# A change to a kernel

A Trainium2 kernel in raw Bass. Each change is traced through the code before it is run; then its result is given, and at the end why.

## The inputs

From the reference program:

~~~python
kernel_name = 'mk_flamingo_gated_d1_seqx_r4_59b707'
~~~

The reference program's inputs, by name, type and shape:

~~~text
x: float32 [4, 512, 256]
ctx_1024: float32 [4, 512, 256]
g_xattn: float32 [1]
g_ffn: float32 [1]
L0_xattn_wq: float32 [256, 256]
L0_xattn_bq: float32 [256]
L0_xattn_wk: float32 [256, 256]
L0_xattn_bk: float32 [256]
L0_xattn_wv: float32 [256, 256]
L0_xattn_bv: float32 [256]
L0_ffn_Wq: float32 [256, 256]
L0_ffn_Wk_c: float32 [256, 64]
L0_ffn_Wv_c: float32 [256, 64]
L0_ffn_Wk: float32 [64, 256]
L0_ffn_Wv: float32 [64, 256]
L0_ffn_Wo: float32 [256, 256]
L0_ffn_W_shared_in: float32 [256, 1024]
L0_ffn_W_shared_out: float32 [512, 256]
L0_ffn_W1_shared: float32 [256, 1024]
L0_ffn_W2_experts: float32 [8, 512, 256]
L0_ffn_Wg_gate: float32 [256, 2]
L0_ffn_We_gate: float32 [256, 8]
L0_ffn_group_bias: float32 [2]
L0_ffn_expert_bias: float32 [8]
L0_ffn_norm1_w: float32 [256]
L0_ffn_norm2_w: float32 [256]
~~~

## The kernel

This version passes the check below. Parts that the changes do not touch are left out, as marked.

~~~python
from contextlib import ExitStack
import numpy as np
import concourse.bass as bass
from concourse import mybir
F32 = mybir.dt.float32
BF16 = mybir.dt.bfloat16
I32 = mybir.dt.int32
U32 = mybir.dt.uint32
ALU = mybir.AluOpType
ACT = mybir.ActivationFunctionType
AX = mybir.AxisListType
P = 128
HG = 4
NTERM = 6
NPART = 3
MPART = 2
# ... lines 17 to 19 left out
PROB_SLOTS = 3
# ... lines 21 to 26 left out
def flamingo_block(nc, x, ctx_in, g_xattn, g_ffn, wq, bq, wk, bk, wv, bv,
                   f_wq, f_wkc, f_wvc, f_wk, f_wv, f_wo, f_in, f_out, f_w1, f_w2,
                   f_gg, f_ge, f_gb, f_eb, n1, n2, rope, out):
    B, L, D = x.shape
    NH = 16
    DH = D // NH
    TT = L // P
    CT = D // P
    NG = NH // HG
    HID = f_out.shape[0]
    HT = HID // P
    NE = f_w2.shape[0]
    NGRP = f_gg.shape[1]
    EPG = NE // NGRP
    NR = NGRP + NE
    NT = B * TT
    NPAIR = EPG * (EPG - 1) // 2
    NCLS = NGRP * NPAIR
    NSTAGE = 4
    ROW = D + 8
    DC = f_wkc.shape[1]
    STK = NTERM * DH
# ... lines 49 to 55 left out
    VM = DH + 1
# ... lines 57 to 64 left out
    for n in range(NI):
# ... lines 66 to 72 left out
        if n and INST[n - 1][0] == "s":
            HOOKS.setdefault((n, 0, 13), []).append(("fa", INST[n - 1][1]))
            HOOKS.setdefault((n, 1, 12), []).append(("nf", INST[n - 1][1]))
    def kind_of(stage, m):
        return INST[m][0] if stage == "proj" else "fa"
# ... lines 78 to 83 left out
    for u_ in range(NI * UNITS):
# ... lines 85 to 88 left out
        for stage_, m_ in HOOKS.get((n_, g_, s_), []):
            if stage_ in ("proj", "fa"):
                take_stage(stage_, m_)
    SLOT = {key: k for k, key in enumerate(SLOTS)}
    FILLED, EMPTIED, done = {}, {}, {"A": 0, "V": 0}
    for key in SLOTS:
        if key[0] in ("proj", "fa"):
# ... lines 96 to 101 left out
    ORDER = [(0, 1), (0, 2), (0, 3), (1, 3), (1, 2), (3, 2)]
    CLASSES = [(g * EPG + a, g * EPG + b) for g in range(NGRP) for a, b in ORDER]
    RUN = [[], []]
    STARTS = [[], []]
    for c_, lanes in enumerate(CLASSES):
        for lane in range(2):
            if c_ == 0 or CLASSES[c_ - 1][lane] != lanes[lane]:
                STARTS[lane].append(c_)
            RUN[lane].append(len(STARTS[lane]))
    BORDERS = [(6, 0), (6, 1), (3, 0), (1, 1), (5, 0), (2, 1), (9, 0), (4, 1), (11, 0), (7, 1), (8, 1), (10, 1)]
    assert sorted(BORDERS) == sorted((c_, lane) for lane in range(2) for c_ in STARTS[lane][1:])
    COPIES = list(dict.fromkeys(c_ for c_, _ in BORDERS))
    ETILES = []
# ... lines 115 to 142 stand in the diff
    def end_emptied(name, t):
        k = EAT[name, t]
        who = ETILES[k][2]
        return who, sum(w == who for _, _, w in ETILES[:k + 1])
    es = ExitStack()
    with es:
        def sb(name, shape, dt):
            return es.enter_context(nc.sbuf_tensor(name, shape, dt))
        def sem(name):
            return es.enter_context(nc.semaphore(name))
        wT = sb("wT", [P, 3, CT, D], F32)
# ... lines 154 to 156 left out
        fo = sb("fo", [P, CT, D], F32)
        fin = sb("fin", [P, 2, CT, 2 * HID], F32)
        fout = sb("fout", [P, HT, D], F32)
# ... lines 160 to 170 left out
        rank0 = sb("rank0", [P, 1, NGRP, EPG], F32)
        before_ = sb("before", [P, P], F32)
        ones = sb("ones", [P, P], F32)
        upto = sb("upto", [NT * NCLS // 2, 2, NT * NCLS + NCLS], F32)
        tabs = sb("tabs", [P, 6, NCLS], F32)
        tstart = sb("tstart", [P, NT], F32)
        runno = sb("runno", [P, 8], F32)
        xin = [sb(f"xin{i}", [P, TT, D], F32) for i in range(B)]
# ... lines 179 to 181 left out
        hS = sb("hS", [P, NT, HT, P], F32)
        prob = hS[:, 0:12].rearrange("p t c j -> p (t c j)").rearrange("p (s h l) -> p s h l", s=PROB_SLOTS, h=HG)
        sas = hS[:, 12:16].rearrange("p t c j -> p (t c j)").rearrange("p (a t n) -> p a t n", a=2, t=TT)
        sa = [sas[:, i] for i in range(2)]
        nT = sb("nT", [P, CT, L], F32)
        cT = sb("cT", [P, CT, L], F32)
        qk = [sb(f"qk{i}", [P, 2, L], F32) for i in range(2)]
        hT = sb("hT", [P, HT, L], F32)
# ... lines 190 to 195 left out
        srows = mix[:, 0:NT * ROW].rearrange("p (t c) -> p t c", t=NT)
        w2 = sb("w2", [P, HT, NE, D], F32)
# ... lines 198 to 217 left out
        held = hT
        ostage = hT[:].rearrange("p k (u c) -> p (k u) c", u=2)
        hb = [t_.rearrange("p (c j) -> p c j", c=HT) for t_ in th]
# ... lines 221 to 223 left out
        zr = sb("zr", [P, NT, NR], F32)
        ez = sb("ez", [P, NT, NR], F32)
# ... lines 226 to 234 left out
        oh = sb("oh", [P, NT * NCLS + NCLS], F32)
        tmp = sb("tmp", [P, 4 * NT * NCLS], F32)
        totb = sb("totb", [NT * NCLS // 2, 2, P], F32)
# ... lines 238 to 247 left out
        tok = sb("tok", [P, NT], U32)
        ssq = sb("ssq", [P, NT], F32)
        rs = sb("rs", [P, NT], F32)
        ps = es.enter_context(nc.psum_tensor("ps", [P, 8, L], F32))
# ... lines 252 to 254 left out
        scrx = nc.dram_tensor("scrx", [NT * P, D], F32, kind="Internal").ap()
        scrs = nc.dram_tensor("scrs", [NT * P, D], F32, kind="Internal").ap()
        s_w = sem("weights_loaded")
        s_wl = sem("ffn_weights_loaded")
        s_w2 = sem("expert_weights_loaded")
# ... lines 260 to 294 left out
        s_sa = sem("self_attention_ready")
        s_xr = sem("block_normed")
        s_ef = sem("end_tile_full")
        s_ea = sem("end_tile_emptied_by_act")
        s_ev = sem("end_tile_emptied_by_dve")
        s_th = sem("tanh_ready")
        s_zr = sem("router_shifted")
        s_ez = sem("router_exp")
        s_cst = sem("sort_constants_ready")
        s_oh = sem("classes_ready")
        s_tot = sem("class_totals_ready")
        s_plc = sem("places_ready")
        s_run = sem("runs_ready")
        s_scf = sem("rows_scattered")
        s_scx = sem("x1_scattered")
        s_scs = [sem(f"shared_scattered{i}") for i in range(NSTAGE)]
# ... lines 311 to 313 left out
        s_hb = sem("border_tile_copied")
        s_ss = sem("squares_summed")
        s_rs = sem("result_scale_ready")
        s_fin = sem("result_ready")
        s_st = [sem(f"result_stored{i}") for i in range(8)]
# ... lines 319 to 343 left out
        N_CST = 13 + 3 * (len(STARTS[0]) + len(STARTS[1]))
# ... lines 345 to 347 left out
        def _(sp):
            def load_x(b):
                sp.dma_start(xin[b][:], x[b:b + 1].rearrange("b (t p) c -> p (b t) c", p=P)).then_inc(s_ldx[b], 16)
# ... lines 351 to 431 left out
            for n in range(2, NI):
                stack(n)
                if n - 2 < N_LATE:
                    d_, s_ = late[n - 2]
                    sp.dma_start(d_, s_).then_inc(s_wl, 16)
# ... lines 437 to 439 left out
            for e in range(NE):
                sp.dma_start(w2[:, :, e, :], f_w2[e].rearrange("(k p) n -> p k n", p=P)).then_inc(s_w2, 16)
# ... lines 442 to 444 left out
            for b in range(B):
                sp.dma_start(srows[:, b * TT:(b + 1) * TT, :], tiles_of(scrf, b)).then_inc(s_srt[b], 16)
            sp.wait_ge(s_scx, 16 * NT)
            for b in range(B):
                sp.dma_start(xin[b][:], tiles_of(scrx, b)).then_inc(s_sx1, 16)
            for i in range(NSTAGE):
                sp.wait_ge(s_scs[i], 16 * NT // NSTAGE)
            for b in range(B):
                sp.dma_start(src[b], tiles_of(scrs, b)).then_inc(s_ssh, 16)
        @block.gpsimd
        def _(pool):
# ... lines 456 to 509 left out
            def constants():
                cells = NT * NCLS
                half = cells // 2
                pool.memset(before_[:], 1.0).then_inc(s_cst, 1)
                pool.memset(ones[:], 1.0).then_inc(s_cst, 1)
                pool.memset(upto[:], 1.0).then_inc(s_cst, 1)
                pool.wait_ge(s_cst, 3)
                pool.affine_select(out=before_[:], in_=before_[:], compare_op=ALU.is_gt, fill=0.0, base=0,
                                   pattern=[[1, P]], channel_multiplier=-1).then_inc(s_cst, 1)
                for i in range(2):
                    pool.affine_select(out=upto[:, i, 0:cells], in_=upto[:, i, 0:cells], compare_op=ALU.is_gt, fill=0.0,
                                       base=-half * i, pattern=[[1, cells]], channel_multiplier=-1).then_inc(s_cst, 1)
                    pool.affine_select(out=upto[:, i, cells:], in_=upto[:, i, cells:], compare_op=ALU.is_gt, fill=0.0,
                                       base=-half * i, pattern=[[NT, NCLS]], channel_multiplier=-1).then_inc(s_cst, 1)
                pool.iota(tstart[:], pattern=[[P, NT]], base=0, channel_multiplier=0,
                          allow_small_or_imprecise_dtypes=True).then_inc(s_cst, 1)
                pool.iota(runno[:], pattern=[[1, 8]], base=1, channel_multiplier=0,
                          allow_small_or_imprecise_dtypes=True).then_inc(s_cst, 1)
                pool.iota(rows[:, :, D + 4], pattern=[[P, NT]], base=0, channel_multiplier=1,
                          allow_small_or_imprecise_dtypes=True).then_inc(s_cst, 1)
                pool.memset(rows[:, :, D + 5:ROW], 0.0).then_inc(s_cst, 1)
                pool.memset(tabs[:, 0:4, :], 0.0).then_inc(s_cst, 1)
                pool.wait_ge(s_cst, 13)
                for lane in range(2):
                    e = 0
                    for r, c in enumerate(STARTS[lane]):
                        end = STARTS[lane][r + 1] if r + 1 < len(STARTS[lane]) else NCLS
                        pool.memset(tabs[:, lane, c:c + 1], 1.0).then_inc(s_cst, 1)
                        pool.memset(tabs[:, 4 + lane, c:end], float(r + 1)).then_inc(s_cst, 1)
                        pool.memset(tabs[:, 2 + lane, c:c + 1], float(CLASSES[c][lane] - e)).then_inc(s_cst, 1)
                        e = CLASSES[c][lane]
# ... lines 541 to 546 left out
            for n in range(NI):
                for g in range(NG):
                    gi = n * NG + g
                    for s in range(STEPS):
                        if s == AT_HEADS and gi > 0 and group_inst(gi - 1)[0] == "c":
                            add_heads(group_inst(gi - 1)[1], (gi - 1) % NG)
                        for stage, m in HOOKS.get((n, g, s), []):
                            if stage == "stats":
                                stats(m)
                            elif stage == "proj":
                                split(m)
                            elif stage == "fa":
                                row_scale(m, "y")
            row_scale(B - 1, "y")
            def spread(dst, tile, source, done):
                pool.indirect_dma_start(dst[:], bass.IndirectOffsetOnAxis(ap=place[:, tile:tile + 1], axis=0), source, None).then_inc(done, 16)
# ... lines 563 to 587 stand in the diff
        def _(act):
            act.wait_ge(s_ws, 16 * N_SMALL)
            nc.scalar.activation(tg[:], gates[:], ACT.Tanh).then_inc(s_tg, 1)
            def copy_values(gi):
                act.wait_ge(s_pv, TT * (gi + 1))
                if gi:
                    act.wait_ge(s_rf, turned[gi - 1])
                nc.scalar.activation(oT[:], ps[:, 6, :], ACT.Copy).then_inc(s_oc, 1)
            def max_turned(gi):
                act.wait_ge(s_mtf, gi + 1)
                ge(act, s_mrow, (gi - 1) * 16 * MPART)
                nc.scalar.activation(mTs[:, gi % 2, :], slot_bank(("turned", gi))[:, 0:L // 2].bitcast(BF16)[0:MPART * HG, :],
                                     ACT.Copy).then_inc(s_mts, 1)
# ... lines 601 to 605 left out
            def normalise(m, half):
                kind, b = INST[m]
                norm = "x" if kind == "c" else "x1"
                e = 2 * NORMS.index(norm) + b % 2
                act.wait_ge(s_ny[norm], b + 1)
                for tt in (2 * half, 2 * half + 1):
                    last = nc.scalar.activation(src[b][:, tt, :], xin[b][:, tt, :], ACT.Identity,
                                                bias=shift_[:, e, tt:tt + 1], scale=scale_[:, e, tt:tt + 1])
                last.then_inc(s_src, 1)
# ... lines 615 to 617 left out
            def first_part(m, X, key):
                act.wait_ge(s_ta, EMPTIED[key][1])
                ge(act, s_scr[X], m * SCR[X])
                nc.scalar.activation(parts[X][:, 0], qk[X][:], ACT.Copy).then_inc(s_p0[X], 1)
            def second_part(m, X):
                act.wait_ge(s_r0[X], m + 1)
                nc.scalar.activation(parts[X][:, 1], qk[X][:], ACT.Copy).then_inc(s_p1[X], 1)
            def cross_tile(m, t):
                key = ("proj", m, t)
                if t < 2 * CT:
                    nc.scalar.activation((nT, cT)[t // CT][:, t % CT, :], full(key), ACT.Copy).then_inc(s_ta, 1)
                elif t < 8:
                    X, o = divmod(t - 4, 2)
# ... lines 631 to 635 left out
            def self_tile(m, t):
                key = ("proj", m, t)
                if t < CT:
                    nc.scalar.activation(nT[:, t, :], full(key), ACT.Copy).then_inc(s_ta, 1)
                elif t == 4:
                    nc.scalar.activation(cT[:, 0, :], full(key), ACT.Copy).then_inc(s_ta, 1)
                elif t >= 7:
# ... lines 643 to 646 left out
                    nc.scalar.activation(vp[m % 2][:, 2 * h:2 * h + 2, :, 0:DH], v, ACT.Copy).then_inc(s_ta, 1)
# ... lines 648 to 656 left out
            def turned_attention(b):
                for t in range(CT):
                    nc.scalar.activation(nT[:, t, :], full(("fa", b, t)), ACT.Copy).then_inc(s_ta, 1)
# ... lines 660 to 667 left out
            for n in range(NI):
                for g in range(NG):
                    gi = n * NG + g
                    for s in range(STEPS):
# ... lines 672 to 676 left out
                        nc.scalar.activation(prob[:, kt % PROB_SLOTS, s % HG, :], slot_bank(("unit", u)),
                                             ACT.Exp, scale=SC).then_inc(s_exp, 1)
# ... lines 679 to 684 left out
                        for stage, m in HOOKS.get((n, g, s), []):
                            if stage == "norm0":
                                normalise(m, 0)
                            elif stage == "norm1":
                                normalise(m, 1)
                            elif stage == "proj":
                                project(m)
                            elif stage == "second":
                                second_part(m, 1)
                            elif stage == "fa":
                                turned_attention(m)
            copy_values(GROUPS - 1)
            def end_full(name, t):
                act.wait_ge(s_ef, EAT[name, t] + 1)
                return end_bank(name, t)
            def end_turn(name, b):
                for c in range(CT):
                    nc.scalar.activation(xT[b][:, c, :], end_full(f"{name}{b}", c), ACT.Copy).then_inc(s_ea, 1)
            def tanh(k, name, b, p):
# ... lines 704 to 730 stand in the diff
                if j >= 4:
                    act.wait_ge(s_ef, BORDER_USED[COPIES[j - 4]])
                at = act.value_load(btile[0:1, c:c + 1], min_val=0, max_val=NT - 1)
                nc.scalar.activation(hb[j % 4], hS[:, bass.ds(at, 1)].rearrange("p o c j -> p (o c) j"), ACT.Copy).then_inc(s_hb, 1)
        @block.vector
        def _(dve):
            k = [0]
            def mark(ins):
                k[0] += 1
                ins.then_inc(s_dve, 1)
            def settle():
# ... lines 742 to 750 left out
            V.memset(oh[:, NT * NCLS:], 0.0).then_inc(s_ini, 1)
            V.memset(vp[0][:, :, :, DH:VM], 1.0).then_inc(s_ini, 1)
            V.memset(vp[1][:, :, :, DH:VM], 1.0).then_inc(s_ini, 1)
            for e in range(EPG):
                V.memset(rank0[:, :, :, e:e + 1], float(e)).then_inc(s_ini, 1)
            def setup():
# ... lines 757 to 772 left out
                dve.wait_ge(s_ini, 4 + EPG + 1 + 6)
                dve.sem_inc(s_set, 1)
            def statistics(b, kind, t):
                ge(dve, s_ny[kind], b)
                for tt in range(TT):
                    mark(V.bn_stats(bst[:, NORMS.index(kind), tt, :], t[:, tt, :]))
                ready(s_bst[kind])
            def scaled(b, kind, dst, t, w):
                e = 2 * NORMS.index(kind) + b % 2
# ... lines 782 to 846 left out
            def self_output(b):
                for h in range(TT // 2):
                    add_tile(src[b], h, full(("fa", b, CT + h))).then_inc(s_tv, 1)
                dve.wait_ge(s_tv, EMPTIED["fa", b, 3][1])
# ... lines 851 to 868 left out
            def heads_out(gi):
# ... lines 870 to 882 left out
                elif g == NG - 1:
                    dve.sem_inc(s_sa, 1)
# ... lines 885 to 913 left out
            def end_full(name, t):
                dve.wait_ge(s_ef, EAT[name, t] + 1)
                return end_bank(name, t)
            def end_settle(name, t):
                dve.wait_ge(s_ev, end_emptied(name, t)[1])
# ... lines 919 to 921 left out
            def route_logits(b):
                logits = end_full(f"router{b}", 0)[:, 0:TT * 16].rearrange("p (t n) -> p t n", t=TT)[:, :, 0:NR]
                V.tensor_tensor(lg[:, b * TT:(b + 1) * TT, :], logits, gb_bc[:].unsqueeze(1).to_broadcast([P, TT, NR]),
                                ALU.add).then_inc(s_ev, 1)
# ... lines 926 to 933 left out
            def route_group():
                dve.wait_ge(s_ez, 1)
# ... lines 936 to 946 left out
            def route_rank(d):
                link(V.tensor_tensor(cmp[:, :, :, 0:EPG - d], ee[:, :, :, d:EPG], ee[:, :, :, 0:EPG - d], ALU.is_gt))
                link(V.tensor_tensor(rank[:, :, :, 0:EPG - d], rank[:, :, :, 0:EPG - d], cmp[:, :, :, 0:EPG - d], ALU.add))
                link(V.tensor_tensor(rank[:, :, :, d:EPG], rank[:, :, :, d:EPG], cmp[:, :, :, 0:EPG - d], ALU.subtract))
# ... lines 951 to 971 left out
            def run_numbers():
                dve.wait_ge(s_cst, N_CST)
# ... lines 974 to 978 left out
            def totals():
                o = end_full("totals", 0)[0:NT * NCLS // 2, 0:2 * P]
                V.tensor_copy(totb[:], o.rearrange("p (i j) -> p i j", i=2)).then_inc(s_ev, 1)
                end_settle("totals", 0)
                dve.sem_inc(s_tot, 1)
            def places():
                o = end_full("places", 0)
                t = tmp[:, 0:NCLS * NT].rearrange("p (c t) -> p c t", c=NCLS)
                link(V.tensor_tensor(t, ohc, o[:, 0:NCLS * NT].rearrange("p (c t) -> p c t", c=NCLS), ALU.mult))
                link(V.tensor_reduce(placef[:], t.rearrange("p c t -> p t c"), AX.X, ALU.add))
                mark(V.tensor_copy(place[:], placef[:]))
                V.tensor_copy(bs[:], o[:, NCLS * NT:NCLS * NT + NCLS]).then_inc(s_ev, 1)
                ready(s_plc)
            def runs():
# ... lines 993 to 1003 left out
                ready(s_run)
            def sorted_weights():
                for b in range(B):
                    dve.wait_ge(s_srt[b], 16)
                wv, rn = srows[:, :, D:D + 2], srows[:, :, D + 2:D + 4]
                mark(V.tensor_copy(tok[:], srows[:, :, D + 4]))
# ... lines 1010 to 1012 left out
                for lane in range(2):
                    t = tmp[:, 0:8 * NT].rearrange("p (r t) -> p r t", r=8)
                    link(V.tensor_tensor(t, rn[:, :, lane].unsqueeze(1).to_broadcast([P, 8, NT]),
                                         runno[:].unsqueeze(2).to_broadcast([P, 8, NT]), ALU.is_equal))
                    link(V.tensor_tensor(t, t, wrest[:, :, lane].unsqueeze(1).to_broadcast([P, 8, NT]), ALU.mult))
                    link(V.tensor_reduce(wsel[:, lane, :], t, AX.X, ALU.add))
            def add_shared(b):
                if b == 0:
                    dve.wait_ge(s_ssh, 16 * B)
                y = srows[:, b * TT:(b + 1) * TT, 0:D]
                mark(V.tensor_tensor(y, y, src[b], ALU.add))
            def gate(k):
                name, b, p = GATES[k]
                dve.wait_ge(s_th, k + 1)
                if k:
                    dve.wait_ge(s_ev, gate_done(k - 1))
                V.scalar_tensor_tensor(out=uu[:, k % 2, :], in0=th[k % 4], scalar=1.0, in1=end_full(f"{name}{b}", 2 * p),
                                       op0=ALU.add, op1=ALU.mult).then_inc(s_ev, 1)
                end_settle(f"{name}{b}", 2 * p)
                V.scalar_tensor_tensor(out=hS[:, b * TT:(b + 1) * TT, p, :], in0=uu[:, k % 2, :].rearrange("p (t j) -> p t j", t=TT),
                                       scalar=0.5, in1=end_full(f"{name}{b}", 2 * p + 1).rearrange("p (t j) -> p t j", t=TT),
                                       op0=ALU.mult, op1=ALU.mult).then_inc(s_ev, 1)
            def border(j):
                r = end_full("borders", j)
                for i in range(2):
                    c, lane = BORDERS[2 * j + i]
                    at = dve.value_load(btile[0:1, c:c + 1], min_val=0, max_val=NT - 1)
                    y = srows[:, bass.ds(at, 1), 0:D].rearrange("p o c -> p (o c)")
                    x = RUN[lane][c] - 1
                    ins = V.scalar_tensor_tensor(out=y, in0=r[:, i * D:(i + 1) * D], scalar=wsel[:, lane, x:x + 1], in1=y,
                                                 op0=ALU.mult, op1=ALU.add)
                    if i:
                        ins.then_inc(s_ev, 1)
                        end_settle("borders", j)
                    else:
                        link(ins)
            def base(t):
                r = end_full("base", t)
                y = srows[:, t, 0:D]
# ... lines 1052 to 1057 stand in the diff
            def finish(t):
                if t >= 8:
                    dve.wait_ge(s_st[t % 8], 16 * (t // 8))
                elif t == 0:
                    for i in range(NSTAGE):
                        dve.wait_ge(s_scs[i], 16 * NT // NSTAGE)
                    dve.wait_ge(s_sx1, 16 * B)
                o = ostage[:, t % 8, :]
                dve.wait_ge(s_rs, t + 1)
# ... lines 1067 to 1097 stand in the diff
            gate(11)
            places()
            for k_ in range(12, 16):
                gate(k_)
            runs()
            for k_ in range(16, 2 * B * HT):
# ... lines 1104 to 1118 stand in the diff
        def _(pe):
            MM, TR = nc.tensor.matmul, nc.tensor.transpose
            pe.wait_ge(s_id, 4)
            pe.wait_ge(s_wn, 48)
            for j, w in enumerate((src[0], src[1], sa[0])):
                for c in range(CT):
                    for o in range(CT):
                        last = TR(ps[:, 2 + j, c * D + o * P:c * D + (o + 1) * P], w[:, o, c * P:(c + 1) * P], identf[:])
                last.then_inc(s_wt, 1)
            slots = [0]
            def emptied(key):
                if key[0] == "unit":
                    pe.wait_ge(s_exp, key[1] + 1)
                elif key[0] == "turned":
                    pe.wait_ge(s_mts, key[1] + 1)
                else:
                    who, count = EMPTIED[key]
                    pe.wait_ge(s_ta if who == "A" else s_tv, count)
            def take(key):
                k = slots[0]
                slots[0] += 1
                assert SLOTS[k] == key
# ... lines 1141 to 1143 left out
            def turn(o, t, c):
                for tt in range(TT):
                    last = TR(o[:, tt * P:(tt + 1) * P], t[:, tt, c * P:(c + 1) * P], identf[:])
                return last
            def product(o, terms):
                for j, (w, r) in enumerate(terms):
                    last = MM(o, w, r, start=(j == 0), stop=(j == len(terms) - 1))
                return last
            def row_tile(o, h, w, r, rows):
                for t in range(2):
                    tt = 2 * h + t
                    last = product(o[:, t * D:(t + 1) * D], [(w[:, c, tt * P:(tt + 1) * P], r[:, c, :]) for c in range(rows)])
                return last
            def cross_tile(m, t):
                b = INST[m][1]
                o = take(("proj", m, t))
                if t < CT:
                    if t == 0:
                        pe.wait_ge(s_src, 2 * (m + 1))
                    last = turn(o, src[b], t)
                elif t < 2 * CT:
                    if t == CT:
                        pe.wait_ge(s_ldc, 16 * (b + 1))
                    last = turn(o, ctxs, t - CT)
                elif t < 8:
# ... lines 1169 to 1173 left out
                    last = product(o, [(wT[:, X, c, f * P:(f + 1) * P], r[:, c, :]) for c in range(CT)])
                else:
                    last = row_tile(o, t - 8, cT, wT[:, 2], CT)
                last.then_inc(s_tf, 1)
            def self_tile(m, t):
                b = INST[m][1]
                o = take(("proj", m, t))
                if t < CT:
# ... lines 1182 to 1184 left out
                    last = turn(o, src[b], t)
                elif t < 4:
# ... lines 1187 to 1189 left out
                    last = product(o, [(fq[:, c, f * P:(f + 1) * P], nT[:, c, :]) for c in range(CT)])
                elif t == 4:
                    last = product(o, [(fkvc[:, c, :], nT[:, c, :]) for c in range(CT)])
                elif t < 7:
# ... lines 1194 to 1196 left out
                    last = MM(o, fkv[0:DC, f * P:(f + 1) * P], cT[0:DC, 0, :], start=True, stop=True)
                else:
                    for j in range(2):
                        tt = 2 * (t - 7) + j
                        last = MM(o[:, j * D:(j + 1) * D], cT[DC:2 * DC, 0, tt * P:(tt + 1) * P], fkv[DC:2 * DC, :],
                                  start=True, stop=True)
                last.then_inc(s_tf, 1)
# ... lines 1204 to 1207 left out
            def self_output(b):
                pe.wait_ge(s_sa, b + 1)
                for t in range(CT):
                    turn(take(("fa", b, t)), sa[b % 2], t).then_inc(s_tf, 1)
                for h in range(TT // 2):
# ... lines 1213 to 1215 left out
                    row_tile(o, h, nT, fo, CT).then_inc(s_tf, 1)
# ... lines 1217 to 1221 left out
            def max_pair(q):
# ... lines 1223 to 1228 left out
                for t in range(2):
                    tt = 2 * t2 + t
                    last = MM(ps[:, bank + t, :], qs[0:STK, g, h, tt * P:(tt + 1) * P], ks[0:STK, g, h, :],
                              start=True, stop=True)
                last.then_inc(s_rf, 1)
            def turn_max(gi):
                pe.wait_ge(s_m2, gi + 1)
                o = take(("turned", gi))[:, 0:L // 2].bitcast(BF16)
                for tt in range(TT):
                    last = TR(o[0:MPART * HG, tt * P:(tt + 1) * P],
                              m2[:, gi % 2, tt].rearrange("p s h -> p (s h)"), identb[:])
                last.then_inc(s_mtf, 1)
            def turn_heads(gi):
                pe.wait_ge(s_oc, gi + 1)
                bank = ring_bank()
                for tt in range(TT):
                    last = TR(ps[:, bank, tt * P:(tt + 1) * P], oT[:, tt * P:(tt + 1) * P], identf[:])
                last.then_inc(s_rf, 1)
            def values(gi, kt):
# ... lines 1248 to 1254 left out
                for h in range(HG):
                    last = MM(ps[32 * h:32 * h + VM, 6, :], vp[n % 2][:, kt, g * HG + h, :], prob[:, kk % PROB_SLOTS, h, :],
                              start=(kt == 0), stop=(kt == TT - 1))
                last.then_inc(s_pv, 1)
# ... lines 1259 to 1266 left out
            for n in range(NI):
                for g in range(NG):
                    gi = n * NG + g
                    for s in range(STEPS):
# ... lines 1271 to 1285 left out
                        for stage, m in HOOKS.get((n, g, s), []):
                            if stage == "proj":
                                project(m)
                            elif stage == "fa":
# ... lines 1290 to 1292 left out
            assert slots[0] == len(SLOTS)
            ends = [0]
            def end_empty(k):
                name, t, who = ETILES[k]
                pe.wait_ge(s_ea if who == "A" else s_ev, end_emptied(name, t)[1])
            def end_take(name, t):
                k = ends[0]
                ends[0] += 1
                assert EAT[name, t] == k
                if k >= 8:
                    end_empty(k - 8)
                elif k == 0:
                    pe.wait_ge(s_exp, NI * UNITS)
                elif k == 3:
                    pe.wait_ge(s_oc, GROUPS)
                elif k == 4:
                    pe.wait_ge(s_re, N_RING)
                return end_bank(name, t)
            def end_turn(b):
                pe.wait_ge(s_xr, b + 1)
                for c in range(CT):
                    turn(end_take(f"turn{b}", c), src[b], c).then_inc(s_ef, 1)
            def sorted_turn(b):
                pe.wait_ge(s_srt[b], 16)
                for c in range(CT):
                    turn(end_take(f"sorted{b}", c), srows[:, b * TT:(b + 1) * TT, :], c).then_inc(s_ef, 1)
            def router(b):
                o = end_take(f"router{b}", 0)
                end_empty(EAT[f"turn{b}", CT - 1])
                for tt in range(TT):
                    last = product(o[:, tt * 16:tt * 16 + NR], [(xT[b][:, c, tt * P:(tt + 1) * P], fg[:, c, :]) for c in range(CT)])
                last.then_inc(s_ef, 1)
            def nets(b, tiles, name="nets"):
                for t in tiles:
# ... lines 1327 to 1366 stand in the diff
                        end_empty(EAT[f"nets{b}", NETT - 1])
# ... lines 1368 to 1393 stand in the diff
    ang = np.arange(L, dtype=np.float32)[:, None] * inv[None, :]
    t = np.stack([np.cos(ang), np.sin(ang)]).astype(np.float32)
    return np.ascontiguousarray(np.repeat(t.transpose(0, 2, 1), nh, axis=1))
_INS = ["x", "ctx_1024", "g_xattn", "g_ffn", "L0_xattn_wq", "L0_xattn_bq", "L0_xattn_wk", "L0_xattn_bk", "L0_xattn_wv",
        "L0_xattn_bv", "L0_ffn_Wq", "L0_ffn_Wk_c", "L0_ffn_Wv_c", "L0_ffn_Wk", "L0_ffn_Wv", "L0_ffn_Wo", "L0_ffn_W_shared_in",
        "L0_ffn_W_shared_out", "L0_ffn_W1_shared", "L0_ffn_W2_experts", "L0_ffn_Wg_gate", "L0_ffn_We_gate",
        "L0_ffn_group_bias", "L0_ffn_expert_bias", "L0_ffn_norm1_w", "L0_ffn_norm2_w"]
def kernel(**inputs):
    import concourse.bacc as _bacc
    from concourse.bass_utils import run_bass_kernel_spmd as _run
    nc = _bacc.Bacc("TRN2", target_bir_lowering=False, num_devices=1)
    arrays, args = {}, []
    given = {name: np.ascontiguousarray(inputs[name]) for name in _INS}
    B, L, D = given["x"].shape
# ... lines 1408 to 1415 left out
~~~

## The check

Each version is built for the chip and then run in the instruction-level simulator with its race detector on. The run must end, and the outputs must be finite and agree with the reference within bounds. A version can fail by a data race, a semaphore race, a deadlock, NaN or inf, wrong values, a read of memory that it has not written, or a refusal by the build. The simulator fills memory that was never written with NaN and refuses most reads of bytes that still belong to an earlier tile.

## Change 1, to the kernel above

~~~diff
--- before.py
+++ after.py
@@ -115,28 +115,36 @@
     def take_end(name, tiles, who):
         ETILES.extend((name, t, who) for t in tiles)
     NETT = 2 * HT
-    for b_ in range(B - 1):
-        take_end(f"turn{b_}", range(CT), "A")
-        take_end(f"router{b_}", range(1), "V")
-    take_end("fa", range(CT), "A")
-    take_end("nets0", range(2), "V")
-    take_end("fo", range(TT // 2), "V")
-    take_end("nets0", range(2, NETT), "V")
-    take_end(f"turn{B - 1}", range(CT), "A")
-    take_end(f"router{B - 1}", range(1), "V")
-    take_end("nets1", range(NETT), "V")
-    take_end("nets2", range(4), "V")
-    take_end("totals", range(1), "V")
-    take_end("nets2", range(4, NETT), "V")
-    take_end("places", range(1), "V")
-    take_end("nets3", range(NETT), "V")
-    for b_ in range(B):
-        take_end(f"fout{b_}", range(TT // 2), "A")
-    for b_ in range(B):
-        take_end(f"sorted{b_}", range(CT), "A")
-        take_end(f"routed{b_}", range(NETT), "V")
-    take_end("borders", range(len(BORDERS) // 2), "V")
-    take_end("base", range(NT), "V")
+    LAST = [("turn", 0), ("nets", 0, 0, 2), ("fa",), ("turn", 1), ("nets", 0, 2, 3), ("fo",), ("router", 0), ("nets", 0, 3, 5),
+            ("turn", 2), ("router", 1), ("nets", 0, 5, 7), ("router", 2), ("nets", 0, 7, NETT),
+            ("turn", 3), ("nets", 1, 0, 2), ("router", 3), ("nets", 1, 2, NETT), ("nets", 2, 0, 4), ("totals",),
+            ("nets", 2, 4, NETT), ("places",), ("nets", 3, 0, NETT), ("fout", 0), ("fout", 1), ("sorted", 0),
+            ("fout", 2), ("routed", 0, 0, 6), ("sorted", 1), ("routed", 0, 6, NETT), ("fout", 3)]
+    for b_ in range(1, B):
+        if b_ + 1 < B:
+            LAST += [("routed", b_, 0, 6), ("sorted", b_ + 1), ("routed", b_, 6, NETT)]
+        else:
+            LAST += [("routed", b_, 0, NETT)]
+    LAST += [("base", 0), ("borders",)] + [("base", t_) for t_ in range(1, NT)]
+    for name_, *at_ in LAST:
+        if name_ in ("turn", "sorted"):
+            take_end(f"{name_}{at_[0]}", range(CT), "A")
+        elif name_ == "router":
+            take_end(f"router{at_[0]}", range(1), "V")
+        elif name_ in ("nets", "routed"):
+            take_end(f"{name_}{at_[0]}", range(at_[1], at_[2]), "V")
+        elif name_ == "fa":
+            take_end("fa", range(CT), "A")
+        elif name_ == "fo":
+            take_end("fo", range(TT // 2), "V")
+        elif name_ in ("totals", "places"):
+            take_end(name_, range(1), "V")
+        elif name_ == "fout":
+            take_end(f"fout{at_[0]}", range(TT // 2), "A")
+        elif name_ == "borders":
+            take_end("borders", range(len(BORDERS) // 2), "V")
+        else:
+            take_end("base", at_, "V")
     EAT = {(name, t): k for k, (name, t, _) in enumerate(ETILES)}
     def end_bank(name, t):
         return ps[:, END_BANKS[EAT[name, t] % 8], :]
@@ -563,25 +571,30 @@
             pool.wait_ge(s_plc, 1)
             for t in range(NT):
                 spread(scrf, t, rows[:, t, :], s_scf)
-            for t in range(NT):
-                spread(scrx, t, xin[t // TT][:, t % TT, :], s_scx)
-            for j in range(NT // 2):
-                b, h = divmod(j, TT // 2)
-                pool.wait_ge(s_ea, end_emptied(f"fout{b}", h)[1])
-                for t in range(2):
-                    spread(scrs, 2 * j + t, held[:, j % NSTAGE, t * D:(t + 1) * D], s_scs[j % NSTAGE])
+            for b in range(B):
+                for j in range(b * TT // 2, (b + 1) * TT // 2):
+                    pool.wait_ge(s_ea, end_emptied(f"fout{b}", j % (TT // 2))[1])
+                    for t in range(2):
+                        spread(scrs, 2 * j + t, held[:, j % NSTAGE, t * D:(t + 1) * D], s_scs[j % NSTAGE])
+                if b == 1:
+                    for t in range(NT):
+                        spread(scrx, t, xin[t // TT][:, t % TT, :], s_scx)
             def result_scale(t):
                 pool.wait_ge(s_ss, t + 1)
                 link(pool.tensor_scalar(rs[:, t:t + 1], ssq[:, t:t + 1], 1.0 / D, 1e-6, ALU.mult, ALU.add))
                 pool.tensor_tensor(rs[:, t:t + 1], rs[:, t:t + 1], mhalf[:, 0:1], ALU.pow).then_inc(s_rs, 1)
             outs = out.rearrange("b l c -> (b l) c")
-            for t in range(NT + 1):
-                if t < NT:
-                    result_scale(t)
-                if t:
-                    pool.wait_ge(s_fin, t)
-                    pool.indirect_dma_start(outs, bass.IndirectOffsetOnAxis(ap=tok[:, t - 1:t], axis=0),
-                                            ostage[:, (t - 1) % 8, :], None).then_inc(s_st[(t - 1) % 8], 16)
+            def store(t):
+                pool.wait_ge(s_fin, t + 1)
+                pool.indirect_dma_start(outs, bass.IndirectOffsetOnAxis(ap=tok[:, t:t + 1], axis=0),
+                                        ostage[:, t % 8, :], None).then_inc(s_st[t % 8], 16)
+            for t in range(NT):
+                if t == NT - 1:
+                    store(t - 1)
+                result_scale(t)
+                if 0 < t < NT - 1:
+                    store(t - 1)
+            store(NT - 1)
             for a in range(8):
                 pool.wait_ge(s_st[a], 16 * NT // 8)
         @block.scalar
@@ -704,27 +717,27 @@
                 if k >= 4:
                     act.wait_ge(s_ev, gate_half(k - 4))
                 nc.scalar.activation(th[k % 4], end_full(f"{name}{b}", 2 * p), ACT.Tanh, scale=0.5).then_inc(s_th, 1)
-            for b in range(B - 1):
-                end_turn("turn", b)
-            for c in range(CT):
-                nc.scalar.activation(nT[:, c, :], end_full("fa", c), ACT.Copy).then_inc(s_ea, 1)
-            for b in range(B):
-                for p in range(HT):
-                    tanh(b * HT + p, "nets", b, p)
-                if b == 0:
-                    end_turn("turn", B - 1)
-                if b == 1:
-                    act.wait_ge(s_zr, 1)
-                    nc.scalar.activation(ez[:], zr[:], ACT.Exp).then_inc(s_ez, 1)
-            for j in range(NT // 2):
-                b, h = divmod(j, TT // 2)
-                if j >= NSTAGE:
-                    act.wait_ge(s_scs[j % NSTAGE], 32 * (j // NSTAGE))
-                nc.scalar.activation(held[:, j % NSTAGE, :], end_full(f"fout{b}", h), ACT.Copy).then_inc(s_ea, 1)
-            for b in range(B):
-                end_turn("sorted", b)
-                for p in range(HT):
-                    tanh((B + b) * HT + p, "routed", b, p)
+            def held_shared(b):
+                for h in range(TT // 2):
+                    j = b * TT // 2 + h
+                    if j >= NSTAGE:
+                        act.wait_ge(s_scs[j % NSTAGE], 32 * (j // NSTAGE))
+                    nc.scalar.activation(held[:, j % NSTAGE, :], end_full(f"fout{b}", h), ACT.Copy).then_inc(s_ea, 1)
+            for name, *at in LAST:
+                if name in ("turn", "sorted"):
+                    end_turn(name, *at)
+                elif name in ("nets", "routed"):
+                    for p in range(HT):
+                        if at[1] <= 2 * p < at[2]:
+                            tanh((B * (name == "routed") + at[0]) * HT + p, name, at[0], p)
+                    if (name, at[0]) == ("nets", 1) and at[2] == NETT:
+                        act.wait_ge(s_zr, 1)
+                        nc.scalar.activation(ez[:], zr[:], ACT.Exp).then_inc(s_ez, 1)
+                elif name == "fa":
+                    for c in range(CT):
+                        nc.scalar.activation(nT[:, c, :], end_full("fa", c), ACT.Copy).then_inc(s_ea, 1)
+                elif name == "fout":
+                    held_shared(*at)
             act.wait_ge(s_run, 1)
             act.wait_ge(s_ev, gate_done(2 * B * HT - 1))
             for j, c in enumerate(COPIES):
@@ -1052,6 +1065,8 @@
                 link(V.scalar_tensor_tensor(out=y, in0=r[:, 0:D], scalar=wb[:, t, 0:1], in1=y, op0=ALU.mult, op1=ALU.add))
                 V.scalar_tensor_tensor(out=y, in0=r[:, D:2 * D], scalar=wb[:, t, 1:2], in1=y, op0=ALU.mult, op1=ALU.add).then_inc(s_ev, 1)
                 end_settle("base", t)
+            def squares(t):
+                y = srows[:, t, 0:D]
                 mark(V.tensor_tensor_reduce(out=tmp[:, 0:D], in0=y, in1=y, scale=1.0, scalar=0.0, op0=ALU.mult, op1=ALU.add,
                                             accum_out=ssq[:, t:t + 1]))
                 ready(s_ss)
@@ -1067,31 +1082,33 @@
                 link(V.scalar_tensor_tensor(out=o, in0=srows[:, t, 0:D], scalar=rs[:, t:t + 1], in1=n2_bc[:], op0=ALU.mult, op1=ALU.mult))
                 mark(V.tensor_tensor(o, o, xin[t // TT][:, t % TT, :], ALU.add))
                 ready(s_fin)
-            for b in range(B - 1):
-                route_logits(b)
             gate(0)
             for h in range(TT // 2):
                 add_tile(src[B - 1], h, end_full("fo", h)).then_inc(s_ev, 1)
             end_settle("fo", 1)
             statistics(B - 1, "y", src[B - 1])
+            route_logits(0)
             gate(1)
+            route_logits(1)
             gate(2)
+            route_logits(2)
             norm_y(B - 1)
             gate(3)
+            gate(4)
             route_logits(B - 1)
             route_shift()
-            gate(4)
+            gate(5)
             route_group()
-            gate(5)
-            for d in range(1, EPG):
-                route_rank(d)
+            route_rank(1)
             gate(6)
+            route_rank(2)
+            route_rank(3)
             route_weights()
+            gate(7)
             classes()
-            gate(7)
             lanes()
+            gate(8)
             run_numbers()
-            gate(8)
             gate(9)
             totals()
             gate(10)
@@ -1104,15 +1121,21 @@
                 gate(k_)
                 if k_ == 24:
                     sorted_weights()
-                if k_ >= 28:
-                    add_shared(k_ - 28)
+                if k_ == 2 * B * HT - 2:
+                    for b in range(B):
+                        add_shared(b)
             settle()
             dve.wait_ge(s_run, 1)
+            base(0)
             for j in range(len(BORDERS) // 2):
                 border(j)
-            for t in range(NT):
+            squares(0)
+            for t in range(1, NT):
+                if t == NT - 1:
+                    finish(t - 1)
                 base(t)
-                if t:
+                squares(t)
+                if t < NT - 1:
                     finish(t - 1)
             finish(NT - 1)
         @block.tensor
@@ -1327,40 +1350,32 @@
                     n, half = divmod(t, 2)
                     f = half * HID + n * P
                     o = end_take(f"{name}{b}", t)
-                    if t == 0 and name == "routed":
-                        end_empty(EAT[f"sorted{b}", CT - 1])
+                    if t == 0:
+                        end_empty(EAT[f"sorted{b}" if name == "routed" else f"turn{b}", CT - 1])
                     product(o, [(fin[:, int(name == "routed"), c, f:f + P], xT[b][:, c, :]) for c in range(CT)]).then_inc(s_ef, 1)
             HALF = NT * NCLS // 2
-            pe.wait_ge(s_wl, 16 * N_LATE)
-            for b in range(B - 1):
-                end_turn(b)
-                router(b)
-            pe.wait_ge(s_sa, B)
-            for c in range(CT):
-                turn(end_take("fa", c), sa[(B - 1) % 2], c).then_inc(s_ef, 1)
-            nets(0, range(2))
-            for h in range(TT // 2):
-                o = end_take("fo", h)
-                if h == 0:
-                    end_empty(EAT["fa", CT - 1])
-                row_tile(o, h, nT, fo, CT).then_inc(s_ef, 1)
-            nets(0, range(2, NETT))
-            end_turn(B - 1)
-            router(B - 1)
-            nets(1, range(NETT))
-            nets(2, range(4))
-            o = end_take("totals", 0)
-            pe.wait_ge(s_oh, 1)
-            pe.wait_ge(s_cst, N_CST)
-            for i in range(2):
-                last = MM(o[0:HALF, i * P:(i + 1) * P], oh[:, i * HALF:(i + 1) * HALF], ones[:], start=True, stop=True)
-            last.then_inc(s_ef, 1)
-            nets(2, range(4, NETT))
-            o = end_take("places", 0)
-            pe.wait_ge(s_tot, 1)
-            product(o[:, 0:NT * NCLS + NCLS], [(before_[:], oh[:])] + [(totb[:, i], upto[:, i]) for i in range(2)]).then_inc(s_ef, 1)
-            nets(3, range(NETT))
-            for b in range(B):
+            def self_turn():
+                pe.wait_ge(s_sa, B)
+                for c in range(CT):
+                    turn(end_take("fa", c), sa[(B - 1) % 2], c).then_inc(s_ef, 1)
+            def self_output_end():
+                for h in range(TT // 2):
+                    o = end_take("fo", h)
+                    if h == 0:
+                        end_empty(EAT["fa", CT - 1])
+                    row_tile(o, h, nT, fo, CT).then_inc(s_ef, 1)
+            def totals():
+                o = end_take("totals", 0)
+                pe.wait_ge(s_oh, 1)
+                pe.wait_ge(s_cst, N_CST)
+                for i in range(2):
+                    last = MM(o[0:HALF, i * P:(i + 1) * P], oh[:, i * HALF:(i + 1) * HALF], ones[:], start=True, stop=True)
+                last.then_inc(s_ef, 1)
+            def places():
+                o = end_take("places", 0)
+                pe.wait_ge(s_tot, 1)
+                product(o[:, 0:NT * NCLS + NCLS], [(before_[:], oh[:])] + [(totb[:, i], upto[:, i]) for i in range(2)]).then_inc(s_ef, 1)
+            def shared_output(b):
                 for h in range(TT // 2):
                     o = end_take(f"fout{b}", h)
                     if h == 0:
@@ -1368,26 +1383,53 @@
                     for t in range(2):
                         last = product(o[:, t * D:(t + 1) * D], [(hS[:, b * TT + 2 * h + t, c, :], fout[:, c, :]) for c in range(HT)])
                     last.then_inc(s_ef, 1)
-            for b in range(B):
-                sorted_turn(b)
-                nets(b, range(NETT), "routed")
-            pe.wait_ge(s_w2, 16 * NE)
-            for j in range(len(BORDERS) // 2):
-                o = end_take("borders", j)
-                for i in range(2):
-                    c, lane = BORDERS[2 * j + i]
-                    at = COPIES.index(c)
-                    pe.wait_ge(s_hb, at + 1)
-                    last = product(o[:, i * D:(i + 1) * D], [(hb[at % 4][:, k, :], w2[:, k, CLASSES[c][lane], :]) for k in range(HT)])
-                last.then_inc(s_ef, 1)
-            pe.wait_ge(s_run, 1)
-            for t in range(NT):
+            def borders():
+                for j in range(len(BORDERS) // 2):
+                    o = end_take("borders", j)
+                    for i in range(2):
+                        c, lane = BORDERS[2 * j + i]
+                        at = COPIES.index(c)
+                        pe.wait_ge(s_hb, at + 1)
+                        last = product(o[:, i * D:(i + 1) * D], [(hb[at % 4][:, k, :], w2[:, k, CLASSES[c][lane], :]) for k in range(HT)])
+                    last.then_inc(s_ef, 1)
+            def base(t):
+                if t == 0:
+                    pe.wait_ge(s_w2, 16 * NE)
+                    pe.wait_ge(s_run, 1)
+                    end_empty(EAT[f"routed{B - 1}", NETT - 1])
                 o = end_take("base", t)
                 for lane in range(2):
                     e = pe.value_load(ebase[0:1, lane, t:t + 1], min_val=0, max_val=NE - 1)
                     last = product(o[:, lane * D:(lane + 1) * D],
                                    [(hS[:, t, k, :], w2[:, k, bass.ds(e, 1), :].rearrange("p o n -> p (o n)")) for k in range(HT)])
                 last.then_inc(s_ef, 1)
+            pe.wait_ge(s_wl, 16 * N_LATE)
+            for name, *at in LAST:
+                if name == "turn":
+                    end_turn(*at)
+                elif name == "nets":
+                    nets(at[0], range(at[1], at[2]))
+                elif name == "fa":
+                    self_turn()
+                elif name == "fo":
+                    self_output_end()
+                elif name == "router":
+                    router(*at)
+                elif name == "totals":
+                    totals()
+                elif name == "places":
+                    places()
+                elif name == "fout":
+                    shared_output(*at)
+                elif name == "sorted":
+                    sorted_turn(*at)
+                elif name == "routed":
+                    nets(at[0], range(at[1], at[2]), "routed")
+                elif name == "borders":
+                    borders()
+                else:
+                    base(*at)
+            assert ends[0] == len(ETILES)
 N_SMALL, N_LARGE, N_LATE = 10, 10, 3
 def rope_table(L, dh, nh):
     inv = (np.float32(1.0) / np.float32(10000.0) ** (np.arange(0, dh, 2, dtype=np.float32) / np.float32(dh))).astype(np.float32)
~~~

### Trace

1. Hunks in order.
 - ETILES: the end-phase tile list is rebuilt from `LAST`; this changes `EAT`, the slot `EAT % 8` in `END_BANKS`, and counts from `end_emptied`.
 - Pool: `scrs` scatters are grouped by b, the `scrx` scatters move behind b = 1, and the result stores become `store(t)`.
 - ACT: the end loop walks `LAST`; `held_shared(b)` replaces the flat `fout` loop.
 - DVE `base`: the sum of squares moves to `squares(t)`.
 - DVE sequence: `route_logits`, gates, ranks, `add_shared`, `base(0)` and `finish` are reordered.
 - PE nets: `t == 0` now waits for the turn or sorted tiles.
 - PE sequence: blocks become functions, driven by `LAST`.

2. Sizes. `gate(k)` runs to 2·B·HT, and the old `if k_ >= 28: add_shared(k_ - 28)` covers B blocks, so B = 4 and HT = 4. A bank holds L = 512 fp32 and `row_tile` puts two D columns in one bank, which fits D = 256 and CT = 2. Then TT = 4, NT = 16, NETT = 8.

3. Numbering of the new list:
 - turn0 = 0,1 (A); nets0 t0,t1 = 2,3 (V); fa = 4,5 (A); turn1 = 6,7 (A).
 - `("nets", 0, 2, 3)` is nets0 t2 = 8 (V); fo = 9,10 (V); router0 = 11 (V).
 - nets0 t3,t4 = 12,13 (V); turn2 = 14,15 (A); router1 = 16 (V); nets0 t5,t6 = 17,18 (V); router2 = 19; nets0 t7 = 20.
 - turn3 = 21,22; nets1 t0,t1 = 23,24; router3 = 25.
 - At the tail: routed3 = 90 to 97, base0 = 98, borders = 99 to 104, base1 to base15 = 105 to 119.

4. PE order. PE iterates the same `LAST`, and `assert EAT[name, t] == k` holds because each function takes its tiles in list order. `nets(0, range(2, 3))` takes tile 8 alone. The build assertion closes.

5. ACT order. `if at[1] <= 2 * p < at[2]` gives p = 0 for (0,2), p = 1 for (2,3), p = 2 for (3,5), p = 3 for (5,7) and none for (7,8). Every tanh is issued once, in order of k. The A tiles are emptied in list order: turn0, fa, turn1, turn2, turn3, then fout and sorted. The s_ea counts therefore agree with `end_emptied`.

6. DVE order: do the V tiles empty in list order? The unchanged function is
 `who = ETILES[k][2]`; `return who, sum(w == who for _, _, w in ETILES[:k + 1])`.
 So a V tile's count is its rank among V tiles in the list: t0 = 1, t1 = 2, t2 = 3, fo0 = 4, fo1 = 5, router0 = 6, t3 = 7.
 The new DVE sequence is `gate(0)`, then `add_tile(src[B - 1], h, end_full("fo", h)).then_inc(s_ev, 1)` for h = 0, 1, then `end_settle("fo", 1)`. `gate(1)`, which empties t2, comes only later, after `route_logits(0)`.

7. Values of s_ev. `gate(0)` adds one for t0; its `end_settle("nets0", 0)` needs 1 and passes. Its second instruction adds one for t1, giving 2. The two fo adds give 4. Then `end_settle("fo", 1)` is `dve.wait_ge(s_ev, end_emptied(name, t)[1])`, which is `wait_ge(s_ev, 5)`.
 The fifth increment would come from `route_logits(0)`, later on this same engine. Could another engine supply it? The semaphore is "end_tile_emptied_by_dve", and every printed increment of it is on DVE; Pool, ACT and PE increment s_ea, s_th, s_ef and others. DVE stops here for good.

8. Cross-check with the old order, in case a V increment was overlooked. There, router0 to router2 = 1 to 3, nets0 t0,t1 = 4,5 and fo = 6,7. DVE ran three `route_logits`, `gate(0)` and two adds, making 7, exactly the wait's 7. The counting model fits, so the new shortfall of one is real.

9. What else runs on? PE at tile 16 waits for tile 8 through `pe.wait_ge(s_ea if who == "A" else s_ev, ...)` with count 3. That value is reached by the fo0 add, not by t2. PE may then write router1 into the bank of nets0 t2, which ACT's tanh k = 1 reads and gate(1) has not read.
 Does an ACT wait order that read? Tiles 14 and 15 wait only for turn1's copies, which ACT issues before tanh k = 1, and `router(1)` waits for turn1 too. Nothing orders the tanh read before PE's write, so this is also an exposed PSUM reuse. In time, tanh k = 1 can start once tile 8 is full, many PE tiles earlier; gate(1)'s read never runs because DVE is stuck.

10. How far PE gets. Tile 17 needs fo0, count 4, and passes; tile 18 needs fo1, count 5, and never passes. ACT then waits for tile 18 in tanh k = 3, or earlier at tanh k = 4's dependencies. Pool waits in `row_scale(B - 1, "y")` for DVE's `statistics(B - 1, "y", src[B - 1])`, which DVE never reaches. All engines stop.

11. Remaining places.
 - `scrx` before `fout2`: xin rows are only read, and SP's `s_scx` total is still 16·NT.
 - `held_shared(2)`, j = 4 and 5, waits for 32 on stage 0 and 1, which j = 0 and 1 scatter; no cycle.
 - `store(t - 1)` for t = 15 precedes `result_scale(15)`; DVE runs `finish(14)` before `base(15)`, which agrees.
 - `squares(0)` follows the borders, so it reads finished rows; y is re-derived inside it.
 - PE base0 precedes the borders, matching DVE's `base(0)` first, and `end_empty(EAT["routed3", 7])` covers hS.

12. Weighing. The DVE self-wait at `end_settle("fo", 1)` needs 5 with at most 4 increments issued before it, and this holds on every schedule. The reuse of tile 8's bank is a second fault, which a detector could report while PE runs ahead; it concerns an ACT read that normally finishes well before. The forecast is a hang, with a reported data race the alternative.

Verdict before the run: it deadlocks (chance of passing: 3 in 100).

### Result

The version failed with a data race.

~~~text
PsumBankConflict: PSUM bank conflict (core 0): PE WRITE(ps) and the earlier Activation READ(ps) both use PSUM bank 0, partitions 0-31, and nothing orders them: the earlier instruction is Activation instruction #761 and engine PE is only synchronized with Activation instructions through #760.
Prior Instruction I-2863 : ACT Activation wait:S[end_tile_full]>=9 out=[dt.float32@qk0_set+512:[[1024, 128], [1, 512]]] in=[dt.float32@ps_set:[[4096, 128], [1, 512]], 0, 0.5, 0] func=ActivationFunctionType.Tanh  update:S[tanh_ready]++1
Current Instruction I-8657 :  PE Matmult wait:S[end_tile_emptied_by_act]>=6 out=[dt.float32@ps_set:[[4096, 128], [1, 10]]] in=[dt.float32@fg_set:[[20, 128], [1, 10]], dt.float32@rope_sb_set:[[1024, 128], [1, 128]]] start_tensor_calc=True stop_tensor_calc=False tile_size=(128, 128) tile_position=(0, 0) 
~~~

## Trying a fix

Step 9: ACT #761, `s_ef>=9`, is tanh 1 reading tile 8; PE's write is router1, tile 16, and its `s_ea>=6` reaches only turn1's copy, #760. Steps 6 and 7 give the root. `LAST` must list V tiles in DVE's order, with gate pairs whole, also at routers 1 and 2.

~~~diff
--- before.py
+++ after.py
@@ -116,6 +116,6 @@
         ETILES.extend((name, t, who) for t in tiles)
     NETT = 2 * HT
-    LAST = [("turn", 0), ("nets", 0, 0, 2), ("fa",), ("turn", 1), ("nets", 0, 2, 3), ("fo",), ("router", 0), ("nets", 0, 3, 5),
-            ("turn", 2), ("router", 1), ("nets", 0, 5, 7), ("router", 2), ("nets", 0, 7, NETT),
+    LAST = [("turn", 0), ("nets", 0, 0, 2), ("fa",), ("turn", 1), ("fo",), ("router", 0), ("nets", 0, 2, 4),
+            ("turn", 2), ("router", 1), ("nets", 0, 4, 6), ("router", 2), ("nets", 0, 6, NETT),
             ("turn", 3), ("nets", 1, 0, 2), ("router", 3), ("nets", 1, 2, NETT), ("nets", 2, 0, 4), ("totals",),
             ("nets", 2, 4, NETT), ("places",), ("nets", 3, 0, NETT), ("fout", 0), ("fout", 1), ("sorted", 0),
~~~

The V order becomes t0, t1, fo0, fo1, router0, t2, t3, router1, t4, t5, router2, t6, t7, as DVE empties it. `end_settle("fo", 1)` then needs 4, which is supplied. Tile 16 waits for fo0, and tile 19 reuses t2's bank after gate 1 with count 6. Tiles 0 to 7 and those from 21 on keep their numbers. The risk is a later fault in the reordered tail that the stop at fo hid, likely around aliased buffers. Chance of passing: 77 in 100.

The patched version passed the check.

The pass bears out the cut of `LAST`; the patched version was not run on a chip. It cures the fault: V ranks again match DVE's order. It gives up three placements on PE, nets0 t2 ahead of fo and router0, t4 ahead of turn2 and router1, and t6 ahead of router2, and keeps the rest of the interleaving. The later fault that the forecast feared did not appear.

## Why change 1 failed

The rule is in the code: `end_emptied` makes a V tile's release value its rank among V tiles in the list, and one count stands for one tile only if DVE empties tiles in that order. Before the change it did: three `route_logits`, `gate(0)`, then the fo adds, as in the old list.

A chip is exposed too: the wait proves nothing about that bank, and if the write did meet the read, the Trainium skill's PSUM page says that colliding reads mostly return wrong data. Moreover `end_settle("fo", 1)` waits for 5 with 4 increments before it, a hang by the code (the check stopped at the race first). The patched order asks for 4 and has 4.

The trace in hindsight. Steps 6 and 7 found the cause, and step 9 found the reported pair. Step 12 ranked them wrongly: "it concerns an ACT read that normally finishes well before". Elapsed time does not count: the check runs with its race detector on, and the message says "nothing orders them". The printed code showed which comes first: DVE's stop does not hold PE back from tile 16, which needs only `s_ev` 3 and `s_ea` 6, and PE itself stops only at tile 18, which wants `s_ev` 5. So the race is met on PE's way to the hang.

Step 10 also slips: "or earlier at tanh k = 4's dependencies" cannot hold, since ACT issues k = 3 first.

To carry over. When a shared release count is ranked from a tile list, and the list or the emptying engine's order changes, replay that engine's increments against the list. If a wrong increment both releases a bank early and leads to a later hang, forecast the unordered access that is issued before the engines stop.
